# A change to a kernel

A Trainium2 kernel in raw Bass. Each change is traced through the code before it is run; then its result is given, and at the end why.

## The inputs

From the reference program:

~~~python
kernel_name = 'mk_lm_tower_d1_tok_ids768_r4_bd8a55'
~~~

The reference program's inputs, by name, type and shape:

~~~text
x: int32 [16, 128]
itok_BS_0_15: int32 [16, 128]
itok_BS_0_3: int32 [16, 128]
itok_BS_0_9999: int32 [16, 128]
itok_BS_0_2047: int32 [16, 128]
fside_BS_age_tau: float32 [16, 128]
fside_BS_delays_tau: float32 [16, 128]
L0_tok_word_table: float32 [8000, 192]
L0_tok_modalities_table: float32 [16, 192]
L0_tok_seg_table: float32 [4, 192]
L0_tok_npi_table: float32 [2500, 192]
L0_tok_posi_table: float32 [512, 192]
L0_tok_age_w: float32 [1, 191]
L0_tok_age_b: float32 [191]
L0_tok_age_w0: float32 [1, 1]
L0_tok_age_b0: float32 [1]
L0_tok_delay_w: float32 [1, 191]
L0_tok_delay_b: float32 [191]
L0_tok_delay_w0: float32 [1, 1]
L0_tok_delay_b0: float32 [1]
L0_tok_ln_gamma: float32 [192]
L0_tok_ln_beta: float32 [192]
L0_attn_qkv_w: float32 [576, 192]
L0_attn_qkv_b: float32 [576]
L0_attn_proj_w: float32 [192, 192]
L0_attn_proj_b: float32 [192]
L0_attn_q_norm_w: float32 [16]
L0_attn_k_norm_w: float32 [16]
L0_ffn_ln_w: float32 [192]
L0_ffn_w_router: float32 [192, 16]
L0_ffn_wi: float32 [16, 192, 768]
L0_ffn_wo: float32 [16, 768, 192]
~~~

## The kernel

This version passes the check below. Parts that the changes do not touch are left out, as marked.

~~~python
from contextlib import ExitStack
import concourse.bass as bass
from concourse import mybir
F32 = mybir.dt.float32
BF16 = mybir.dt.bfloat16
I32 = mybir.dt.int32
U32 = mybir.dt.uint32
ALU = mybir.AluOpType
ACT = mybir.ActivationFunctionType
AX = mybir.AxisListType.X
P = 128
NSEQ = 16
D = 192
HALF = D // 2
HEADS = 12
HD = D // HEADS
GROUPS = 3
CHUNKS = HEADS // GROUPS
HPAD = 32
NE = 16
# ... lines 21 to 23 left out
SLOTS = NSEQ * CAP
BT = P // 2
SPLIT = SLOTS // BT
NLISTS = NE * SPLIT
# ... lines 28 to 31 left out
WCOL = WI_COLS + WO_COLS
# ... lines 33 to 37 left out
NPAIR = NSEQ // 2
NBLK = NSEQ * P // BT + NE
# ... lines 40 to 50 left out
ARENA_FIRST = 9
WCOL_SPARE = 3968
def tower_kernel(nc, t, out):
    assert NBLK == 48 and NTILE == 24
    ctx = ExitStack()
    with ctx:
# ... lines 57 to 59 left out
        def sem(name):
            if name not in sems:
                sems[name] = ctx.enter_context(nc.semaphore("s_" + name))
            return sems[name]
        weights = sb("weights", [P, NE * WCOL])
        w_by_expert = weights[:, :].rearrange("p (e c) -> p e c", e=NE)
# ... lines 66 to 74 left out
        arena = carver(weights, ARENA_FIRST * WCOL, NE * WCOL)
        share_a = carver(shared, 0, SHARED)
        share_b = carver(shared, 0, SHARED)
        tau_rows = arena(WCOL)[0:4, 0:NSEQ * P]
        xn = [arena(D) for _ in range(2)]
        xT_pair = arena(4 * P)
        xT = [xT_pair[:, u * 2 * P:(u + 1) * 2 * P] for u in range(2)]
        squares = [arena(2 * HEADS * (HD + 1)).rearrange("p (h d) -> p h d", d=HD + 1) for _ in range(2)]
        qk_pad = [arena(2 * HEADS * HPAD) for _ in range(2)]
        turned = arena(4 * CHUNKS * P)
# ... lines 85 to 91 stand in the diff
        oT = [arena(2 * P) for _ in range(2)]
        pvT = [share_a(HEADS * HPAD) for _ in range(2)]
        nT = oT
        probs_pair = share_a(2 * HEADS * P)
        probsT = [probs_pair[:, u * HEADS * P:(u + 1) * HEADS * P] for u in range(2)]
        waves = [probs_pair[:, k * 4 * D:(k + 1) * 4 * D].rearrange("p (u f) -> p u f", u=2) for k in range(4)]
        wqkv = share_a(2 * 3 * D)[0:HALF + 1, :].rearrange("p (k f) -> p k f", k=2)
        wproj = share_a(2 * D)[0:HALF + 1, :].rearrange("p (k f) -> p k f", k=2)
        w_now = [[share_b(WCOL) for _ in range(2)] for _ in range(2)]
        warm = share_a(256)
        share_a(768)
        eq = share_a(NSEQ * NE).rearrange("p (n e) -> p n e", e=NE)
        bases = share_a(NSEQ * NE).rearrange("p (n e) -> p n e", e=NE)
        rank_a, rank_b, rank_c = (share_a(8 * NE).rearrange("p (n e) -> p n e", e=NE) for _ in range(3))
        chosen = share_a(2 * P)[:, 0:8 * NE // 2].bitcast(BF16).rearrange("p (n e) -> p n e", e=NE)
# ... lines 107 to 113 stand in the diff
        x2 = [share_a(D) for _ in range(2)]
        o_sb = [share_a(D) for _ in range(2)]
        hid = share_b(FF)
        hidT = share_b(FC * P)
        res = [share_b(D) for _ in range(2)]
        gT = share_b(2 * P)
        grow = [share_b(ROW) for _ in range(4)]
        ident = sb("ident", [P, P])
        identb = sb("identb", [P, 3, P], BF16)
        guard16 = [sb(f"guard16{u}", [P, GW], BF16) for u in range(2)]
        guardT = [sb(f"guardT{u}", [GW, P], BF16) for u in range(2)]
        wrout = sb("wrout", [HALF, 2, NE])
# ... lines 126 to 128 left out
        ids = sb("ids", [P, NSEQ, 4], I32)
        pair_table = shared[0:MODAL_V * SEG_V, 0:2 * D]
        rawid = shared[:, 2 * D:2 * D + 5 * NSEQ].bitcast(I32).rearrange("p (k n) -> p k n", k=5)
        wrapped = shared[:, 2 * D + 5 * NSEQ:2 * D + 10 * NSEQ].rearrange("p (k n) -> p k n", k=5)
# ... lines 133 to 135 left out
        expert_iota = sb("expert_iota", [P, NE])
        token_iota = sb("token_iota", [P, NSEQ])
        pair_small = sb("small", [P, 2, 160])
        small = [pair_small[:, u, :] for u in range(2)]
        ms_qk = sb("ms_qk", [P, 2, 2 * HEADS])
        rs_qk = sb("rs_qk", [P, 2, 2 * HEADS])
        nr_qk = sb("nr_qk", [P, 2, 2 * HEADS])
        slots = sb("slot_i", [P, NSEQ], I32)
        tokens = sb("tokens", [P, NSEQ], I32)
        rev_iota = sb("rev_iota", [P, NE])
        lens = sb("lens", [P, 5, NSEQ])
        lasts = sb("lasts", [P, 5, NSEQ])
        total = sb("total", [P, NE])
# ... lines 149 to 160 left out
        banks = ctx.enter_context(nc.psum_tensor("psum", [P, 8, 512], F32))
        psum = [banks[:, 4 * u:4 * u + 4, :] for u in range(2)]
        psum_s = banks[:, 0:3, :]
        psum_t = banks[:, 3, :]
        psum_q = [banks[:, 4 + u, :] for u in range(2)]
        psum_m = [banks[:, 6 + u, :] for u in range(2)]
# ... lines 167 to 174 left out
        rows = nc.dram_tensor("token_rows", [NSEQ * P, ROW], F32).ap()
# ... lines 176 to 179 left out
        def seqs(i):
            return [(u, 2 * i + u) for u in range(2)]
        def live(i):
            return not isinstance(i, int) or 0 <= i < NPAIR
        def gathered(n):
            return sem(f"gathered{n % 4}")
# ... lines 186 to 196 stand in the diff
            for i in range(NPAIR + DEPTH):
                turn(i)
        DEPTH = 4
# ... lines 200 to 205 stand in the diff
        @block.sync
        def _(sp):
            def load(name, dst, src):
                sp.dma_start(dst, src).then_inc(sem(name), 16)
            load("raw_ids", rawid[:, :, :], t["ids"].rearrange("k p n -> p k n"))
            load("pair_parts", pair_table[:, 0:D], t["modal_table"].unsqueeze(1).broadcast_to([MODAL_V, SEG_V, D]))
# ... lines 212 to 215 left out
            sp.wait_ge(sem("pair_sum"), 1)
# ... lines 217 to 223 left out
            sp.wait_ge(sem("zeroed"), 1)
            load("lists0", lists.rearrange("(p q) o -> p (q o)", p=P), no_token)
            def load_expert(e):
                loaded = sem(f"weights{e}")
                for b in range(2):
                    f = slice(b * WI2, (b + 1) * WI2)
                    sp.dma_start(w_by_expert[:, e, f], t["wi"][e][b * D2:b * D2 + P, f]).then_inc(loaded, 16)
                    sp.dma_start(w_by_expert[REST[b], e, FF:WI_COLS],
                                 t["wi"][e][REST_D[b], f]).then_inc(loaded, 16)
                sp.dma_start(w_by_expert[:, e, WI_COLS:WCOL].rearrange("p (k f) -> p k f", k=FC),
                             t["wo"][e].rearrange("(k p) f -> p k f", p=P)).then_inc(loaded, 16)
            def load_expert_at(e):
                at = e * WCOL
                for b in range(2):
                    f = slice(b * WI2, (b + 1) * WI2)
                    sp.dma_start(weights[:, bass.ds(at + b * WI2, WI2)],
                                 t["wi"][bass.ds(e, 1), b * D2:b * D2 + P, f].rearrange("o p f -> p (o f)")).then_inc(sem("weights"), 16)
                    sp.dma_start(weights[REST[b], bass.ds(at + FF, WI2)],
                                 t["wi"][bass.ds(e, 1), REST_D[b], f].rearrange("o p f -> p (o f)")).then_inc(sem("weights"), 16)
                sp.dma_start(weights[:, bass.ds(at + WI_COLS, WO_COLS)].rearrange("p (k f) -> p k f", k=FC),
                             t["wo"][bass.ds(e, 1), :, :].rearrange("o (k p) f -> p (o k) f", p=P)).then_inc(sem("weights"), 16)
            def store_and_load(i, experts):
                for u, n in seqs(i):
                    sp.wait_ge(sem("out0"), n + 1)
                    sp.dma_start(rows[bass.ds(n * P, P), :], row[u]).then_inc(sem("out_plain"), 16)
                    sp.dma_start(out[bass.ds(n * P, P), :], x2[u]).then_inc(sem("out_plain"), 16)
                for e in experts:
                    load_expert_at(e)
            sp.wait_ge(sem("xn"), 2)
            for e in range(EARLY):
                load_expert_at(e)
            for i in range(ARENA_FIRST - EARLY):
                store_and_load(i, [i + EARLY])
                if i == 1:
                    sp.wait_ge(sem("p_time"), NPAIR)
                    load_expert(ARENA_FIRST)
                if i == 3:
                    load_expert(13)
# ... lines 262 to 273 stand in the diff
            sp.wait_ge(sem("scattered0"), 16 * (NTILE // 2))
            sp.wait_ge(sem("scattered1"), 16 * (NTILE // 2))
        @block.gpsimd
        def _(pool):
            nc.gpsimd.memset(ident[:, :], 0.0).then_inc(sem("g"), 1)
            nc.gpsimd.memset(identb[:, :, :], 1.0).then_inc(sem("g"), 1)
# ... lines 280 to 282 left out
            nc.gpsimd.affine_select(out=identb[:, 2, :], in_=identb[:, 2, :], compare_op=ALU.is_equal, fill=0.0,
                                    base=0, pattern=[[-1, P]], channel_multiplier=1).then_inc(sem("ident"), 1)
            nc.gpsimd.affine_select(out=identb[:, 0, :], in_=identb[:, 0, :], compare_op=ALU.is_ge, fill=0.0,
                                    base=0, pattern=[[1, P]], channel_multiplier=-1).then_inc(sem("ident"), 1)
            nc.gpsimd.memset(mhalf[:, :, :], -0.5).then_inc(sem("g"), 1)
            nc.gpsimd.iota(expert_iota[:, :], [[1, NE]], base=0, channel_multiplier=0,
                           allow_small_or_imprecise_dtypes=True).then_inc(sem("ident"), 1)
            nc.gpsimd.iota(token_iota[:, :], [[P, NSEQ]], base=0, channel_multiplier=1,
# ... lines 291 to 295 left out
            nc.gpsimd.iota(rev_iota[:, :], [[-1, NE]], base=NE, channel_multiplier=0,
# ... lines 297 to 299 left out
            def gather_terms(i, parts):
                for k in parts:
                    if k == 3 and i == 0:
                        pool.wait_ge(sem("pair_stored"), 16)
                    for u, n in seqs(i):
                        G.indirect_dma_start(
                            out=terms[i][:, k, u, :], out_offset=None, in_=tables[k],
# ... lines 307 to 313 stand in the diff
                        out=words[i % 2][:, u, :], out_offset=None, in_=tables[0],
                        in_offset=bass.IndirectOffsetOnAxis(ap=ids[:, n, 0:1], axis=0),
                    ).then_inc(gathered(n), 16)
            def gather_rest(i):
                pool.wait_ge(sem("timed"), i + 1)
                for u, n in seqs(i):
                    G.indirect_dma_start(
                        out=h_all[:, n * D:(n + 1) * D], out_offset=None, in_=tables[1],
                        in_offset=bass.IndirectOffsetOnAxis(ap=ids[:, n, 1:2], axis=0), compute_op=ALU.add,
                    ).then_inc(added(n), 16)
                for u, n in seqs(i):
                    pool.wait_ge(gathered(n), gathered_before(n) + 16)
                    G.indirect_dma_start(
                        out=words[i % 2][:, u, :], out_offset=None, in_=tables[2],
                        in_offset=bass.IndirectOffsetOnAxis(ap=ids[:, n, 2:3], axis=0), compute_op=ALU.add,
                    ).then_inc(gathered(n), 16)
                for u, n in seqs(i):
                    pool.wait_ge(added(n), added_before(n) + 16)
                    G.indirect_dma_start(
                        out=h_all[:, n * D:(n + 1) * D], out_offset=None, in_=tables[3],
                        in_offset=bass.IndirectOffsetOnAxis(ap=ids[:, n, 3:4], axis=0), compute_op=ALU.add,
                    ).then_inc(added(n), 16)
# ... lines 336 to 338 left out
            def p1(i):
                power(i, (MV + 1, RSTD1), "var1", "rstd1")
            def p2(i):
                if i:
                    pool.wait_ge(sem("xn"), 2 * i)
                power(i, (MV2 + 1, RSTD2), "var2", "rstd2")
# ... lines 345 to 352 left out
            def enlist(n):
                if n == 0:
                    pool.wait_ge(sem("lists0"), 16)
                    pool.wait_ge(sem("halves"), 4)
                pool.wait_ge(sem("slots"), batch_of(n) + 1)
                G.indirect_dma_start(
                    out=lists, out_offset=bass.IndirectOffsetOnAxis(ap=slots[:, n:n + 1], axis=0),
# ... lines 360 to 377 stand in the diff
                        enlist(n)
                if t == 10:
                    for n in range(11, NSEQ):
                        enlist(n)
# ... lines 382 to 398 stand in the diff
                pool.wait_ge(sem("blk_entry"), 1)
                G.indirect_dma_start(
                    out=blk_token[:, q:q + 1], out_offset=None, in_=lists,
                    in_offset=bass.IndirectOffsetOnAxis(ap=blk_entry[:, q:q + 1], axis=0),
                ).then_inc(sem(f"blk_token{q % 4}"), 16)
            def gather_rows(q):
# ... lines 405 to 409 left out
            def scatter(q):
                pool.wait_ge(sem("res"), q + 1)
                G.indirect_dma_start(
                    out=out, out_offset=bass.IndirectOffsetOnAxis(ap=oidx[q % 2][:, :], axis=0),
                    in_=res[q % 2], in_offset=None, bounds_check=NSEQ * P - 1, oob_is_err=False,
# ... lines 415 to 417 left out
            pool.wait_ge(sem("out_plain"), 32 * (NSEQ - 2))
# ... lines 419 to 432 left out
        def _(act):
# ... lines 434 to 436 left out
            def rounded(p):
                act.wait_ge(sem("p_time"), p + 1)
                freed(act, sem("timed"), p - 3)
                S.activation(waves[p % 4], time_ps[p % 3][:, :, 0:2 * D], ACT.Identity, bias=round_up[:, 0:1]).then_inc(sem("rounded"), 1)
            def sines(p):
                act.wait_ge(sem("fraction"), p + 1)
                S.activation(waves[p % 4], waves[p % 4], ACT.Sin, scale=TWO_PI_BELOW).then_inc(sem("sin"), 1)
            def xn_in(i):
                act.wait_ge(sem("nmr2"), i + 1)
                freed(act, sem("p_xT"), i)
                for u, n in seqs(i):
                    normalize(xn[u], h_all[:, n * D:(n + 1) * D], u, RSTD2, NMR2).then_inc(sem("xn"), 1)
            def xT_in(i):
# ... lines 450 to 453 left out
                S.copy(xT_pair[0:HALF, :], psum_t[0:HALF, :]).then_inc(sem("xT"), 1)
            def squared(i, u):
                act.wait_ge(sem(f"p_qk{u}"), i + 1)
                freed(act, sem(f"ssq{u}"), i)
                S.activation(squares[u][:, :, 0:HD], psum_q[u][:, 0:2 * D].rearrange("p (h d) -> p h d", d=HD), ACT.Square).then_inc(sem(f"sq{u}"), 1)
            def values(i):
# ... lines 460 to 462 left out
                S.copy(v_pair.rearrange("p (h d) -> p h d", d=HPAD)[:, :, 0:HD],
                       psum_t[:, 0:2 * D].rearrange("p (h d) -> p h d", d=HD)).then_inc(sem("v"), 1)
            def kT_in(i, u):
                act.wait_ge(sem(f"p_kT{u}"), i + 1)
                freed(act, sem(f"p_sT{u}"), i)
                S.copy(kT[u][0:GW, :], (psum_t, psum_q[1])[u][0:GW, :]).then_inc(sem(f"kT{u}"), 1)
            def qT_in(i, u):
# ... lines 470 to 473 left out
                S.activation(qT[u][0:GW, :], (psum_q[0], psum_t)[u][0:GW, :], ACT.Copy, scale=qk_scale[0:GW, 0:1]).then_inc(sem(f"qT{u}"), 1)
            def guard_in(i, u):
                act.wait_ge(sem(f"p_guardT{u}"), i + 1)
                freed(act, sem(f"p_sT{u}"), i)
                S.activation(guardT[u][:, :], psum_q[u][0:GW, 0:P], ACT.Copy, scale=-1.0).then_inc(sem(f"guardT{u}"), 1)
# ... lines 479 to 482 left out
            def pv_in(i, u):
# ... lines 484 to 489 left out
                S.copy(pvT[u], psum_m[u][:, 0:HEADS * HPAD]).then_inc(sem(f"pvT{u}"), 1)
            def oT_in(i, u):
                act.wait_ge(sem(f"p_oT{u}"), i + 1)
                freed(act, sem(f"p_logit{u}"), i)
                S.copy(oT[u][0:HALF, :], psum_m[u][0:HALF, 2 * P:4 * P]).then_inc(sem(f"oT{u}"), 1)
            def nT_in(i, u):
                act.wait_ge(sem(f"p_nT{u}"), i + 1)
                act.wait_ge(sem(f"p_y{u}"), i + 1)
                S.copy(nT[u][0:HALF, :], psum_m[u][0:HALF, 2 * P:4 * P]).then_inc(sem(f"nT{u}"), 1)
# ... lines 499 to 502 left out
            def exp_logits(i, u):
                act.wait_ge(sem("eq"), 2 * i + 2)
                S.activation(cols(small[u], EXPS, NE), psum_m[u][:, LG:LG + NE], ACT.Exp,
                             bias=cols(small[u], NEGTOP, 1), scale=cols(small[u], RSTD3 + 1, 1), accum_out=cols(small[u], ZSUM, 1)).then_inc(sem(f"zsum{u}"), 1)
            def act_turn(t):
                if live(t - 3):
                    oT_in(t - 3, 0)
                if live(t - 2):
                    kT_in(t - 2, 1)
                if live(t - 3):
                    oT_in(t - 3, 1)
# ... lines 514 to 520 stand in the diff
                    nT_in(t - 3, 0)
# ... lines 522 to 527 stand in the diff
                    guard_in(t - 2, 1)
                if live(t - 3):
                    exp_logits(t - 3, 0)
# ... lines 531 to 540 stand in the diff
                if live(t - 2):
                    pv_in(t - 2, 1)
                if live(t - 1):
                    qT_in(t - 1, 0)
                    kT_in(t - 1, 0)
# ... lines 546 to 558 stand in the diff
            def turn_rows(q):
                act.wait_ge(sem("b_gT"), q + 1)
                S.copy(gT, psum[0][:, 2, 0:2 * P]).then_inc(sem("gT"), 1)
            def relu(q):
                act.wait_ge(sem("b_hid"), q + 1)
                S.activation(hid.rearrange("p (b c) -> p b c", b=2), hid_ps, ACT.Relu).then_inc(sem("hid"), 1)
            def turn_hid(q):
                act.wait_ge(sem("b_hidT"), q + 1)
                S.copy(hidT, hidT_ps).then_inc(sem("hidT"), 1)
            for u, n in seqs(NPAIR - 1):
                act.wait_ge(sem("base"), n + 1)
                act.wait_ge(sem("normed"), n + 1)
                act.wait_ge(sem("rp"), NPAIR)
                act.dma_start(rows[n * P:(n + 1) * P, :], row[u]).then_inc(sem("rows_last"), 16)
            for u, n in seqs(NPAIR - 1):
# ... lines 574 to 586 left out
        def _(dve):
# ... lines 588 to 606 left out
            V.scalar_tensor_tensor(ids[:, :, 3], wrapped[:, 3, :], float(SEG_V), wrapped[:, 4, :], ALU.mult, ALU.add).then_inc(sem("ids"), 1)
            dve.wait_ge(sem("time"), 32)
            V.tensor_scalar(time_w[:, 0:2 * D], time_w[:, 0:2 * D], 1.0 / TWO_PI, None, ALU.mult).then_inc(sem("time_w"), 1)
            dve.wait_ge(sem("pair_parts"), 32)
            V.tensor_tensor(pair_table[:, 0:D], pair_table[:, 0:D], pair_table[:, D:2 * D], ALU.add).then_inc(sem("pair_sum"), 1)
            V.memset(no_token, 0).then_inc(sem("zeroed"), 1)
# ... lines 613 to 629 stand in the diff
                dve.wait_ge(sem("timed"), i + 1)
                for k in range(2):
                    dve.wait_ge(sem("plain"), 4 * i + k + 1)
                    dve.wait_ge(sem("plain"), 4 * i + 2 + k)
                    V.tensor_tensor(h, h, x[:, 2 * k, :, :], ALU.add).then_inc(sem("plain"), 1)
            def word_rows(i):
                for u, n in seqs(i):
                    dve.wait_ge(gathered(n), gathered_before(n) + 32)
                    dve.wait_ge(added(n), added_before(n) + 32)
                h = h_all[:, 2 * i * D:2 * (i + 1) * D].rearrange("p (u d) -> p u d", u=2)
                V.tensor_tensor(h, h, words[i % 2], ALU.add).then_inc(sem("plain"), 1)
# ... lines 641 to 674 left out
            def h_of(u, n):
                return h_all[:, bass.ds(n * D, D)]
            def es(i):
                dve.wait_ge(sem("plain"), plain_at(i))
                freed(dve, sem("h"), 2 * i)
                variance(i, h_of, STATS, MV, "1")
                with_eps(MV, LN_EPS, "var1")
                for u, n in seqs(i):
                    h = h_of(u, n)
                    V.scalar_tensor_tensor(h, h, cols(small[u], MV, 1), gamma_bc, ALU.subtract, ALU.mult).then_inc(sem("centred"), 1)
            def ed(i):
                dve.wait_ge(sem("rstd1"), i + 1)
                dve.wait_ge(sem("centred"), 2 * i + 2)
                for u, n in seqs(i):
                    h = h_of(u, n)
                    V.scalar_tensor_tensor(h, h, cols(small[u], RSTD1, 1), beta_bc, ALU.mult, ALU.add).then_inc(sem("h"), 1)
            def st2(i):
                dve.wait_ge(sem("h"), 2 * i + 2)
                freed(dve, sem("nmr2"), i)
                variance(i, h_of, STATS, MV2, "2")
                with_eps(MV2, NORM_EPS, "var2")
            def sh2(i):
                dve.wait_ge(sem("rstd2"), i + 1)
                freed(dve, sem("xn"), 2 * i)
                V.scalar_tensor_tensor(both(NMR2), both(MV2), -1.0, both(RSTD2), ALU.mult, ALU.mult).then_inc(sem("nmr2"), 1)
# ... lines 700 to 723 left out
            def mu(i, u):
# ... lines 725 to 728 left out
                V.tensor_tensor(qk_pad[u].rearrange("p (h d) -> p h d", d=HPAD)[:, :, 0:HD],
                                psum_q[u][:, 0:2 * D].rearrange("p (h d) -> p h d", d=HD),
                                rs_qk[:, u, :].unsqueeze(2).broadcast_to([P, 2 * HEADS, HD]), ALU.mult).then_inc(sem(f"qk{u}"), 1)
            def gd(i, u):
                dve.wait_ge(sem(f"p_guard{u}"), i + 1)
                freed(dve, sem(f"p_guardT{u}"), i)
                V.tensor_reduce(guard16[u][:, :].rearrange("p (g c) -> p g c", c=HPAD)[:, :, 0:CHUNKS],
                                psum_s.rearrange("p g (c m) -> p g c m", m=P), AX,
                                ALU.max).then_inc(sem(f"guard{u}"), 1)
            def od(i, u):
                pv = psum_m[u][:, 0:HEADS * HPAD].rearrange("p (h d) -> p h d", d=HPAD)
                dve.wait_ge(sem(f"p_pvback{u}"), i + 1)
                freed(dve, sem(f"p_oT{u}"), i)
                V.reciprocal(cols(small[u], RSUM, HEADS), pv[:, :, HD]).then_inc(sem("rsum"), 1)
                dve.wait_ge(sem("rsum"), 2 * i + u + 1)
                V.tensor_tensor(o_sb[u].rearrange("p (h d) -> p h d", d=HD), pv[:, :, 0:HD],
                                cols(small[u], RSUM, HEADS).unsqueeze(2).broadcast_to([P, HEADS, HD]),
                                ALU.mult).then_inc(sem(f"o{u}"), 1)
            def rs(i, u):
                dve.wait_ge(sem(f"p_y{u}"), i + 1)
                freed(dve, sem("base"), 2 * i)
                V.tensor_tensor(h1[u], psum_m[u][:, 0:D], h_of(u, 2 * i + u), ALU.add).then_inc(sem("h1"), 1)
# ... lines 751 to 769 left out
            def cm(i):
                for u, n in seqs(i):
                    dve.wait_ge(sem(f"p_logit{u}"), i + 1)
                    V.max(cols(small[u], TOP, 8), psum_m[u][:, LG:LG + NE]).then_inc(sem("top"), 1)
# ... lines 774 to 776 left out
                for u, n in seqs(i):
                    V.tensor_scalar(eq[:, n, :], psum_m[u][:, LG:LG + NE], cols(small[u], TOP, 1), None, ALU.is_equal).then_inc(sem("eq"), 1)
# ... lines 779 to 796 left out
            def first_of(b):
# ... lines 798 to 801 left out
                rank_step(V.tensor_tensor(key, eq[:, first:first + count, :], rev_iota[:, :].unsqueeze(1).broadcast_to([P, count, NE]), ALU.mult))
                rank_step(V.tensor_reduce(best, key, AX, ALU.max))
                V.tensor_tensor(chosen[:, 0:count, :], key, best.unsqueeze(2).broadcast_to([P, count, NE]), ALU.is_equal).then_inc(sem("chosen"), 1)
# ... lines 805 to 807 left out
            def place(b):
                first, count = BATCHES[b]
                a, c, best, at, split, col = ranks(b)
                prio, tot = (psum_m[1][:, k * P:k * P + count * NE].rearrange("p (n e) -> p n e", e=NE) for k in range(2))
# ... lines 812 to 815 left out
                for k in range(count):
                    n = first + k
                    dve.wait_ge(sem("bases"), n + 1)
                    to = bases[:, n + 1, :] if n + 1 < NSEQ else total[:, :]
                    V.scalar_tensor_tensor(to, tot[:, k, :], float(CAP), bases[:, n, :], ALU.min, ALU.add).then_inc(sem("bases"), 1)
            def slot(b):
# ... lines 822 to 828 left out
                rank_step(V.tensor_tensor(c, list_edge[:, :].unsqueeze(1).broadcast_to([P, count, SPLIT]), at.unsqueeze(2).broadcast_to([P, count, SPLIT]), ALU.is_lt))
                rank_step(V.tensor_reduce(split, c, AX, ALU.add))
                rank_step(V.scalar_tensor_tensor(at, at, float(NLISTS), col, ALU.mult, ALU.add))
                rank_step(V.scalar_tensor_tensor(at, split, 1.0 - BT * NLISTS, at, ALU.mult, ALU.add))
                assert ranked[0] == RANK_STEPS * (b + 1)
                V.tensor_scalar(slots[:, first:first + count], at, float(SPLIT * NE - NLISTS), None, ALU.add).then_inc(sem("slots"), 1)
# ... lines 835 to 841 stand in the diff
                if live(t - 4):
                    cc(t - 4)
                if live(t - 2):
                    sqr(t - 2, 1)
                    hn(t - 2)
                    mu(t - 2, 0)
                if live(t - 4):
# ... lines 849 to 864 stand in the diff
                    rs(t - 3, 1)
# ... lines 866 to 877 stand in the diff
                    if t - 3 in (3, 6, 7):
                        first_of(batch_of(2 * (t - 3)))
            ones()
            blanks()
            fraction(0)
            fraction(1)
            add_times(0)
            fraction(2)
# ... lines 886 to 909 stand in the diff
            def planned(ins):
                steps[0] += 1
                ins.then_inc(sem("plan"), 1)
                dve.wait_ge(sem("plan"), steps[0])
            dve.wait_ge(sem("bases"), NSEQ + 1)
            dve.wait_ge(sem("halves"), 4)
            big, big2 = (shared[:, 4608 + 512 * k:4608 + 512 * k + NTILE * NE].rearrange("p (j e) -> p j e", e=NE) for k in range(2))
            nb, cum, ones = (cols(plan, a, NE) for a in (16, 32, 48))
            nth, ej, before, within, length, late = (cols(plan, 112 + 32 * a, NTILE) for a in range(6))
            over_k = shared[:, 5632:5632 + NE * SPLIT].rearrange("p (e k) -> p e k", k=SPLIT)
            def over(v):
                return v.unsqueeze(1).broadcast_to([P, NTILE, NE])
            planned(V.memset(ones, 1.0))
            planned(V.scalar_tensor_tensor(over_k, total[:, :].unsqueeze(2).broadcast_to([P, NE, SPLIT]), BT + 0.5,
                                           list_edge[:, :].unsqueeze(1).broadcast_to([P, NE, SPLIT]), ALU.add, ALU.is_gt))
            planned(V.tensor_reduce(nb, over_k, AX, ALU.add))
            planned(V.tensor_tensor_scan(cum, ones, nb, 0.0, ALU.mult, ALU.add))
            planned(V.tensor_scalar(nth, blk_idx[:, :], 1.0, cum[:, NE - 1:NE], ALU.add, ALU.min))
            planned(V.tensor_tensor(big, over(cum), nth.unsqueeze(2).broadcast_to([P, NTILE, NE]), ALU.is_lt))
# ... lines 929 to 936 left out
            def take_weights(q, part):
# ... lines 938 to 940 left out
                for e in range(max(2 * q, ARENA_FIRST), min(2 * q + 2, NE)):
# ... lines 942 to 945 left out
            def columns(q):
                return [dve.value_load(blk_col[k * BT:k * BT + 1, q:q + 1], min_val=0, max_val=(NE - 1) * WCOL) for k in range(2)]
# ... lines 948 to 961 left out
            planned(V.tensor_tensor(big, over(expert_iota[:, :]), ej.unsqueeze(2).broadcast_to([P, NTILE, NE]), ALU.is_equal))
# ... lines 963 to 980 left out
        def _(pe):
            T = nc.tensor
            def halves(dst, src, done):
                T.transpose(dst(0), src[:, 0:HALF], ident[:, :])
                T.transpose(dst(1), src[:, HALF:D], ident[:, :]).then_inc(sem(done), 1)
            def over_d(dst, xt, w, start, width, bias):
                k1 = HALF + 1 if bias else HALF
                T.matmul(dst, xt[0:HALF, 0:P], w[0:HALF, 0, start:start + width], start=True, stop=False)
                return T.matmul(dst, xt[0:k1, P:2 * P], w[0:k1, 1, start:start + width], start=False, stop=True)
            def k_pad(u):
                return qk_pad[u][:, HEADS * HPAD:]
            def tx(i):
                pe.wait_ge(sem("xn"), 2 * i + 2)
                freed(pe, sem("qT1"), i)
                for u in range(2):
                    T.transpose(psum_t[0:HALF, u * 2 * P:u * 2 * P + P], xn[u][:, 0:HALF], ident[:, :])
                    last = T.transpose(psum_t[0:HALF, u * 2 * P + P:(u + 1) * 2 * P], xn[u][:, HALF:D], ident[:, :])
                last.then_inc(sem("p_xT"), 1)
            def qk(i, u):
                pe.wait_ge(sem("xT"), i + 1)
                if i == 0:
                    pe.wait_ge(sem("linear"), 6)
                    pe.wait_ge(sem("const"), 16 * N_CONST)
                freed(pe, sem(f"guardT{u}"), i)
                over_d(psum_q[u][:, 0:2 * D], xT[u], wqkv, 0, 2 * D, True).then_inc(sem(f"p_qk{u}"), 1)
            def vv(i):
                pe.wait_ge(sem("xT"), i + 1)
                over_d(psum_t[:, 0:D], xT[0], wqkv, 2 * D, D, True)
                over_d(psum_t[:, D:2 * D], xT[1], wqkv, 2 * D, D, True).then_inc(sem("p_v"), 1)
            def tk(i, u):
# ... lines 1011 to 1013 left out
                for c in range(CHUNKS):
                    last = T.transpose((psum_t, psum_q[1])[u][0:GW, c * P:(c + 1) * P], k_pad(u)[:, c * GW:(c + 1) * GW], ident[:, :])
                last.then_inc(sem(f"p_kT{u}"), 1)
            def tq(i, u):
# ... lines 1018 to 1020 left out
                for c in range(CHUNKS):
                    last = T.transpose((psum_q[0], psum_t)[u][0:GW, c * P:(c + 1) * P], qk_pad[u][:, c * GW:(c + 1) * GW], ident[:, :])
                last.then_inc(sem(f"p_qT{u}"), 1)
            def gs(i, u):
                pe.wait_ge(sem(f"kT{u}"), i + 1)
                pe.wait_ge(sem(f"qT{u}"), i + 1)
                if i == 0:
                    pe.wait_ge(sem("linear"), NPAIR)
# ... lines 1029 to 1032 left out
                for h in range(HEADS):
                    c, g = divmod(h, GROUPS)
                    rows_ = slice(g * HPAD, (g + 1) * HPAD)
                    last = T.matmul(psum_s[:, g, c * P:(c + 1) * P], qT[u][rows_, c * P:(c + 1) * P],
                                    kT[u][rows_, c * P:(c + 1) * P], start=True, stop=True)
                last.then_inc(sem(f"p_guard{u}"), 1)
            def tg(i, u):
                pe.wait_ge(sem(f"guard{u}"), i + 1)
                T.matmul(psum_q[u][0:GW, 0:P], guard16[u][:, :], identb[:, 2, :], start=True, stop=True).then_inc(sem(f"p_guardT{u}"), 1)
            def sT(i, u):
                pe.wait_ge(sem(f"guard{u}"), i + 1)
                for h in range(HEADS):
                    c, g = divmod(h, GROUPS)
                    rows_ = slice(g * HPAD, (g + 1) * HPAD)
                    T.matmul(psum_s[:, g, c * P:(c + 1) * P], kT[u][rows_, c * P:(c + 1) * P],
                             qT[u][rows_, c * P:(c + 1) * P], start=c == 0, stop=False)
            def sub(i, u):
                pe.wait_ge(sem(f"guardT{u}"), i + 1)
                for h in range(HEADS):
                    c, g = divmod(h, GROUPS)
                    at, rows_ = g * HPAD + c, slice(g * HPAD, g * HPAD + CHUNKS)
                    last = T.matmul(psum_s[:, g, c * P:(c + 1) * P], identb[rows_, 2, at:at + 1].broadcast_to([CHUNKS, P]),
                                    guardT[u][rows_, :], start=False, stop=c == CHUNKS - 1)
                last.then_inc(sem(f"p_sT{u}"), 1)
            def at(i, u):
# ... lines 1058 to 1066 left out
                for h in range(HEADS):
                    c, g = divmod(h, P // HPAD)
                    cut = (h % GROUPS * CHUNKS + h // GROUPS) * P
                    last = T.matmul(psum_m[u][g * HPAD:(g + 1) * HPAD, c * P:(c + 1) * P], v_aug[u][:, h * HPAD:(h + 1) * HPAD],
                                    probsT[u][:, cut:cut + P], start=True, stop=True)
                last.then_inc(sem(f"p_pv{u}"), 1)
            def tp(i, u):
                pe.wait_ge(sem(f"pvT{u}"), i + 1)
                for c in range(HEADS * HPAD // P):
                    last = T.transpose(psum_m[u][:, c * P:(c + 1) * P], pvT[u][:, c * P:(c + 1) * P], ident[:, :])
                last.then_inc(sem(f"p_pvback{u}"), 1)
            def to(i, u):
                pe.wait_ge(sem(f"o{u}"), i + 1)
                halves(lambda k: psum_m[u][0:HALF, (2 + k) * P:(3 + k) * P], o_sb[u], f"p_oT{u}")
            def pr(i, u):
                pe.wait_ge(sem(f"oT{u}"), i + 1)
                over_d(psum_m[u][:, 0:D], oT[u], wproj, 0, D, True).then_inc(sem(f"p_y{u}"), 1)
            def tn(i, u):
                pe.wait_ge(sem("normed"), 2 * i + u + 1)
                pe.wait_ge(sem("h1"), 2 * i + 2)
                halves(lambda k: psum_m[u][0:HALF, (2 + k) * P:(3 + k) * P], row[u], f"p_nT{u}")
            def lg(i, u):
                pe.wait_ge(sem(f"nT{u}"), i + 1)
                over_d(psum_m[u][:, LG:LG + NE], nT[u], wrout, 0, NE, False).then_inc(sem(f"p_logit{u}"), 1)
            def place(b):
                first, count = BATCHES[b]
                pe.wait_ge(sem("chosen"), b + 1)
                pe.wait_ge(sem("zsum1"), (first + count) // 2)
# ... lines 1095 to 1121 stand in the diff
                if t - 3 in (3, 6, 7):
                    place(batch_of(2 * (t - 3)))
                if live(t - 1):
                    qk(t - 1, 1)
                if live(t - 2):
                    sub(t - 2, 1)
                    at(t - 2, 0)
                if live(t - 1):
                    vv(t - 1)
# ... lines 1131 to 1136 stand in the diff
                if live(t - 2):
                    tp(t - 2, 1)
                    to(t - 2, 0)
                if live(t - 1):
                    gs(t - 1, 0)
                    tk(t - 1, 1)
                    tq(t - 1, 1)
            pe.wait_ge(sem("round_up"), 1)
            warm16 = warm.bitcast(BF16)
            for k in range(10):
                T.matmul(psum_t[:, :], warm16[:, 0:P], warm16[:, :], start=True, stop=True)
            pe.wait_ge(sem("time_w"), 2)
            for p in range(NPAIR):
                freed(pe, sem("linear"), p - 2)
                for u, n in seqs(p):
                    last = T.matmul(time_ps[p % 3][:, u, 0:2 * D + 1], tau_rows[0:4, n * P:(n + 1) * P], time_w[0:4, :], start=True, stop=True)
# ... lines 1153 to 1158 stand in the diff
            def turn_rows(q):
                pe.wait_ge(sem(f"rows{q % 4}"), 16 * (q // 4 + 1))
                g, to = grow[q % 4], psum[0][:, 2, :]
                T.transpose(to[:, 0:P], g[:, 0:P], ident[:, :])
                T.transpose(to[:, P:2 * P], g[:, D2:D], ident[:, :]).then_inc(sem("b_gT"), 1)
            def hidden(q):
                pe.wait_ge(sem("gT"), q + 1)
                pe.wait_ge(sem("wi_now"), 2 * q + 2)
                for b in range(2):
                    for k in range(2):
                        T.matmul(hid_ps[k * BT:(k + 1) * BT, b, :], gT[:, b * P + k * BT:b * P + (k + 1) * BT],
                                 w_now[q % 2][k][:, b * WI2:(b + 1) * WI2], start=True, stop=False)
                for b in range(2):
                    for k in range(2):
                        at = (1 - b) * P + k * BT
                        last = T.matmul(hid_ps[k * BT:(k + 1) * BT, b, :], gT[REST[b], at:at + BT],
                                        w_now[q % 2][k][REST[b], FF:WI_COLS], start=False, stop=True)
                last.then_inc(sem("b_hid"), 1)
            def turn_hid(q):
                pe.wait_ge(sem("hid"), q + 1)
                for c in range(FC):
                    last = T.transpose(hidT_ps[:, c * P:(c + 1) * P], hid[:, c * P:(c + 1) * P], ident[:, :])
                last.then_inc(sem("b_hidT"), 1)
            def output(q):
                pe.wait_ge(sem("hidT"), q + 1)
                pe.wait_ge(sem("wo_now"), 2 * q + 2)
                freed(pe, sem("res"), q - 1)
                for c in range(FC):
                    for k in range(2):
# ... lines 1188 to 1193 stand in the diff
                if q + 1 < NTILE:
                    turn_rows(q + 1)
                turn_hid(q)
                if q + 1 < NTILE:
                    hidden(q + 1)
                output(q)
def kernel(**inputs):
# ... lines 1201 to 1215 left out
    arrays = {
        "ids": np.stack([x.T for x in ids]),
# ... lines 1218 to 1227 left out
        "qkv_wT": np.concatenate([a["L0_attn_qkv_w"].T, a["L0_attn_qkv_b"][None]]),
        "proj_wT": np.concatenate([a["L0_attn_proj_w"].T, a["L0_attn_proj_b"][None]]),
# ... lines 1230 to 1238 left out
    out = nc.dram_tensor("tower_out", [NSEQ * P, D], F32, kind="ExternalOutput").ap()
    tower_kernel(nc, t, out)
    r = run_bass_kernel_spmd(nc, [arrays], core_ids=[0])
    return r.results[0]["tower_out"].reshape(NSEQ, P, D)
~~~

## The check

Each version is built for the chip and then run in the instruction-level simulator with its race detector on. The run must end, and the outputs must be finite and agree with the reference within bounds. A version can fail by a data race, a semaphore race, a deadlock, NaN or inf, wrong values, a read of memory that it has not written, or a refusal by the build. The simulator fills memory that was never written with NaN and refuses most reads of bytes that still belong to an earlier tile.

## Change 1, to the kernel above

~~~diff
--- before.py
+++ after.py
@@ -85,7 +85,8 @@
         kT, qT = ([turned[:, (2 * k + u) * CHUNKS * P:(2 * k + u + 1) * CHUNKS * P] for u in range(2)] for k in range(2))
         terms_0 = turned[:, 0:8 * D].rearrange("p (k u d) -> p k u d", k=4, u=2)
         words = [arena(2 * D).rearrange("p (u d) -> p u d", u=2) for _ in range(2)]
-        arena(WCOL_SPARE - 4 * D - 2 * 2 * HEADS)
+        terms_2, terms_3 = (arena(8 * D).rearrange("p (k u d) -> p k u d", k=4, u=2) for _ in range(2))
+        arena(WCOL_SPARE - 20 * D - 2 * 2 * HEADS)
         v_pair = arena(2 * HEADS * HPAD)
         v_aug = [v_pair[:, u * HEADS * HPAD:(u + 1) * HEADS * HPAD] for u in range(2)]
         h_all = arena(NSEQ * D)
@@ -107,7 +108,7 @@
         rank_max, rank_at, rank_split, rank_col = (share_a(8) for _ in range(4))
         terms_1 = share_a(8 * D).rearrange("p (k u d) -> p k u d", k=4, u=2)
         share_a(4 * WCOL - 5376 - 1024 - 2 * NSEQ * NE - 3 * 8 * NE - 2 * P - 32 - 8 * D)
-        terms = (terms_0, terms_1)
+        terms = (terms_0, terms_1, terms_2, terms_3, terms_1)
         row_pair = share_a(2 * ROW).rearrange("p (u c) -> p u c", u=2)
         row = [row_pair[:, u, :] for u in range(2)]
         h1 = [share_a(D) for _ in range(2)]
@@ -186,11 +187,11 @@
         def added(n):
             return sem(f"added{n % 4}")
         def gathered_before(n):
-            return 0 if n < 4 else 32 + 32 * (n // 4)
+            return 64 * (n // 4) if n < 12 else 160 + 32 * (1 - n // 2 % 2)
         def added_before(n):
-            return 32 * (n // 4 - 1)
+            return 32 * (n // 14)
         def plain_at(i):
-            return 4 * i + 4 if i < 2 else 7 + i
+            return 4 * i + 4 if i < PLAIN else 3 * PLAIN + 1 + i
         def batch_of(n):
             return [b for b, (first, count) in enumerate(BATCHES) if first <= n < first + count][0]
         def turns(turn):
@@ -200,6 +201,7 @@
         EARLY = 3
         assert ARENA_FIRST - EARLY == NPAIR - 2
         N_CONST = 6
+        PLAIN = 5
         LG = 0
         RANK_STEPS = 12
         block = ctx.enter_context(nc.Block())
@@ -262,12 +264,13 @@
             store_and_load(NPAIR - 2, [])
             sp.wait_ge(sem("p_sT0"), NPAIR)
             sp.wait_ge(sem("p_sT1"), NPAIR)
-            for e in (10, 11, 12):
+            for e in (10, 11):
                 load_expert(e)
             sp.wait_ge(sem("p_logit0"), NPAIR)
             sp.wait_ge(sem("p_logit1"), NPAIR)
-            load_expert(NE - 2)
-            load_expert(NE - 1)
+            sp.wait_ge(sem("rows2"), 16)
+            for e in (12, NE - 2, NE - 1):
+                load_expert(e)
             sp.wait_ge(sem("out_plain"), 32 * (NSEQ - 2))
             sp.wait_ge(sem("rows_last"), 32)
             sp.wait_ge(sem("out_last"), 32)
@@ -307,7 +310,7 @@
                             in_offset=bass.IndirectOffsetOnAxis(ap=ids[:, n, k:k + 1], axis=0),
                         ).then_inc(gathered(n), 16)
             def gather_words(i):
-                if i >= 4:
+                if i - 2 >= PLAIN:
                     pool.wait_ge(sem("plain"), plain_at(i - 2))
                 for u, n in seqs(i):
                     G.indirect_dma_start(
@@ -360,18 +363,18 @@
                     in_=tokens[:, n:n + 1], in_offset=None, bounds_check=BT * NLISTS - 1, oob_is_err=False,
                 ).then_inc(sem("listed"), 16)
             def pool_turn(t):
-                if 2 <= t and live(t):
+                if 3 <= t and live(t):
                     p1(t)
-                if 2 <= t and live(t + 2):
+                if 3 <= t and live(t + 2):
                     gather_words(t + 2)
                 if t == 10:
                     for n in range(8, 11):
                         enlist(n)
                 if live(t - 3):
                     p3(t - 3)
-                if 2 <= t and live(t):
+                if 3 <= t and live(t):
                     p2(t)
-                if 2 <= t and live(t + 2):
+                if 3 <= t and live(t + 2):
                     gather_rest(t + 2)
                 if t == 7:
                     for n in range(8):
@@ -382,17 +385,19 @@
             pool.wait_ge(sem("g"), 3)
             pool.wait_ge(sem("ids"), 2)
             gather_terms(0, (0, 1, 2, 3))
-            gather_terms(1, (0, 1))
+            gather_terms(1, (0, 1, 2))
             p1(0)
-            gather_terms(1, (2,))
+            gather_terms(1, (3,))
             p2(0)
-            gather_terms(1, (3,))
-            gather_words(2)
-            gather_rest(2)
+            gather_terms(2, (0, 1, 2, 3))
             p1(1)
-            gather_words(3)
+            gather_terms(3, (0,))
             p2(1)
-            gather_rest(3)
+            gather_terms(3, (1, 2, 3))
+            p1(2)
+            gather_terms(4, (0, 1))
+            p2(2)
+            gather_terms(4, (2, 3))
             turns(pool_turn)
             pool.wait_ge(sem("listed"), 16 * NSEQ)
             def list_tile(q):
@@ -514,7 +519,12 @@
                 if live(t - 2):
                     guard_in(t - 2, 0)
                     qT_in(t - 2, 1)
+                if t == 3:
+                    xn_in(2)
+                if live(t - 2):
                     exp_scores(t - 2, 0)
+                if t == 2:
+                    xn_in(1)
                 if live(t - 1):
                     xT_in(t - 1)
                 if live(t - 3):
@@ -522,6 +532,8 @@
                     nT_in(t - 3, 1)
                     base_row(t - 3, 0)
                     base_row(t - 3, 1)
+                if t == 1:
+                    sines(6)
                 if live(t - 1):
                     squared(t - 1, 0)
                 if live(t - 2):
@@ -531,10 +543,12 @@
                     exp_logits(t - 3, 1)
                 if live(t - 1):
                     squared(t - 1, 1)
+                if t == 1:
+                    sines(7)
                 if live(t - 2):
                     exp_scores(t - 2, 1)
                     pv_in(t - 2, 0)
-                if live(t) and t:
+                if live(t) and t > 2:
                     xn_in(t)
                 if live(t - 1):
                     values(t - 1)
@@ -546,13 +560,14 @@
             act.wait_ge(sem("round_up"), 1)
             S.activation(cols(small[0], ZSUM + 1, 1), warm[:, 0:1], ACT.Sin)
             act.wait_ge(sem("round_up"), 2)
-            for p in range(NPAIR):
+            for p in range(6):
                 rounded(p)
-                if p == NPAIR - 1:
-                    xn_in(0)
                 if p:
                     sines(p - 1)
-            sines(NPAIR - 1)
+            rounded(6)
+            rounded(7)
+            xn_in(0)
+            sines(5)
             turns(act_turn)
             hid_ps = psum[0][:, 0:2, 0:WI2]
             hidT_ps = psum[1][:, 0:2, :].rearrange("p b c -> p (b c)")[:, 0:FC * P]
@@ -613,17 +628,18 @@
             def fraction(p):
                 dve.wait_ge(sem("rounded"), p + 1)
                 V.scalar_tensor_tensor(waves[p % 4], waves[p % 4], ROUND, time_ps[p % 3][:, :, 0:2 * D], ALU.subtract, ALU.subtract, reverse1=True).then_inc(sem("fraction"), 1)
-            def add_times(p):
                 h = h_all[:, 2 * p * D:2 * (p + 1) * D].rearrange("p (n d) -> p n d", n=2)
                 dve.wait_ge(sem("fraction"), p + 1)
                 V.tensor_copy(h[:, :, T2V:D], time_ps[p % 3][:, :, 2 * D:2 * D + 1]).then_inc(sem("linear"), 1)
+            def add_times(p):
+                h = h_all[:, 2 * p * D:2 * (p + 1) * D].rearrange("p (n d) -> p n d", n=2)
                 dve.wait_ge(sem("sin"), p + 1)
                 x = waves[p % 4]
                 V.tensor_tensor(h[:, :, 0:T2V], x[:, :, 0:T2V], x[:, :, D:D + T2V], ALU.add).then_inc(sem("timed"), 1)
             def plain_rows(i):
                 x = terms[i]
                 for u, n in seqs(i):
-                    dve.wait_ge(gathered(n), 64)
+                    dve.wait_ge(gathered(n), gathered_before(n) + 64)
                 for k in (0, 2):
                     V.tensor_tensor(x[:, k, :, :], x[:, k, :, :], x[:, k + 1, :, :], ALU.add).then_inc(sem("plain"), 1)
                 h = h_all[:, 2 * i * D:2 * (i + 1) * D].rearrange("p (u d) -> p u d", u=2)
@@ -835,7 +851,7 @@
             def dve_turn(t):
                 if live(t - 2):
                     sqr(t - 2, 0)
-                if live(t - 1) and t > 1:
+                if live(t - 1) and t > 3:
                     sh2(t - 1)
                 if t - 4 in (3, 6, 7):
                     place(batch_of(2 * (t - 4)))
@@ -849,16 +865,37 @@
                     un(t - 4)
                 if live(t - 2):
                     mu(t - 2, 1)
+                if t == 2:
+                    add_times(5)
+                    plain_rows(1)
+                    es(1)
+                    gd(0, 0)
+                    ed(1)
+                    st2(1)
+                    add_times(6)
+                    sh2(1)
+                    add_times(7)
+                    gd(0, 1)
+                    plain_rows(2)
+                    es(2)
+                if t == 3:
+                    ed(2)
+                    st2(2)
+                    gd(1, 0)
+                    sh2(2)
                 if live(t - 3):
                     od(t - 3, 0)
                 if t - 4 in (3, 6, 7):
                     slot(batch_of(2 * (t - 4)))
-                if live(t) and t > 1:
-                    word_rows(t)
+                if live(t) and t > 2:
+                    if t < PLAIN:
+                        plain_rows(t)
+                    else:
+                        word_rows(t)
                     es(t)
                 if live(t - 3):
                     od(t - 3, 1)
-                if live(t - 2):
+                if live(t - 2) and t > 3:
                     gd(t - 2, 0)
                 if live(t - 3):
                     rs(t - 3, 0)
@@ -866,12 +903,12 @@
                     st3(t - 3)
                     nm3(t - 3)
                     v3(t - 3)
-                if live(t) and t > 0:
+                if live(t) and t > 2:
                     ed(t)
                     st2(t)
                 if live(t - 3):
                     sc3(t - 3)
-                if live(t - 2):
+                if live(t - 2) and t > 2:
                     gd(t - 2, 1)
                 if live(t - 3):
                     cm(t - 3)
@@ -886,24 +923,19 @@
             add_times(1)
             fraction(3)
             add_times(2)
+            fraction(4)
+            add_times(3)
             plain_rows(0)
             es(0)
-            fraction(4)
-            add_times(3)
             ed(0)
             st2(0)
             fraction(5)
-            add_times(4)
             sh2(0)
             fraction(6)
-            add_times(5)
             fraction(7)
-            add_times(6)
-            add_times(7)
+            add_times(4)
             constants()
             scale_in()
-            plain_rows(1)
-            es(1)
             dve.wait_ge(sem("ones"), 11)
             turns(dve_turn)
             steps = [0]
@@ -1095,27 +1127,44 @@
                 onehot = chosen[:, 0:count, :].rearrange("p n e -> p (n e)")
                 T.matmul(psum_m[1][:, 0:count * NE], identb[:, 0, :], onehot, start=True, stop=True)
                 T.matmul(psum_m[1][:, P:P + count * NE], identb[:, 1, :], onehot, start=True, stop=True).then_inc(sem("p_place"), 1)
+            def keep_m(u, start, n):
+                for _ in range(n):
+                    T.matmul(psum_m[u][:, start:start + P], identb[:, 1, :], identb[:, 0, :], start=True, stop=True)
+            def keep_t(n):
+                for _ in range(n):
+                    T.matmul(psum_t[:, :], warm16[:, 0:P], warm16[:, :], start=True, stop=True)
             def pe_turn(t):
+                if t == 7:
+                    keep_m(1, 3 * P, 16)
+                if t == 10:
+                    keep_t(6)
                 if live(t - 3):
                     to(t - 3, 1)
                     pr(t - 3, 0)
                     pr(t - 3, 1)
+                if t == 2:
+                    keep_m(0, P, 20)
                 if live(t - 2):
                     tg(t - 2, 0)
                     sT(t - 2, 0)
                     sub(t - 2, 0)
                 if live(t - 1):
                     tx(t - 1)
+                if t == 10:
+                    keep_t(6)
                 if live(t - 3):
                     tn(t - 3, 0)
                     tn(t - 3, 1)
                 if live(t - 2):
+                    keep_m(0, P, 8)
                     gs(t - 2, 1)
                 if live(t - 3):
                     lg(t - 3, 0)
                     lg(t - 3, 1)
                 if live(t - 1):
                     qk(t - 1, 0)
+                if t in (2, 9):
+                    keep_m(0, P, 16)
                 if live(t - 2):
                     tg(t - 2, 1)
                     sT(t - 2, 1)
@@ -1131,6 +1180,8 @@
                 if live(t - 2):
                     at(t - 2, 1)
                     tp(t - 2, 0)
+                if t == 1:
+                    keep_m(0, P, 24)
                 if live(t - 1):
                     tq(t - 1, 0)
                     tk(t - 1, 0)
@@ -1153,6 +1204,7 @@
                 last.then_inc(sem("p_time"), 1)
             pe.wait_ge(sem("ident"), 8)
             pe.wait_ge(sem("ones"), 5)
+            keep_t(10)
             turns(pe_turn)
             hid_ps = psum[0][:, 0:2, 0:WI2]
             hidT_ps = psum[1][:, 0:2, :].rearrange("p b c -> p (b c)")[:, 0:FC * P]
@@ -1188,6 +1240,8 @@
                         last = T.matmul(psum[q % 2][k * BT:(k + 1) * BT, 3, 0:D], hidT[:, c * P + k * BT:c * P + (k + 1) * BT],
                                         w_now[q % 2][k][:, WI_COLS + c * D:WI_COLS + (c + 1) * D], start=c == 0, stop=c == FC - 1)
                 last.then_inc(sem("b_y"), 1)
+            pe.wait_ge(sem("listed"), 16 * NSEQ)
+            keep_t(15)
             turn_rows(0)
             hidden(0)
             for q in range(NTILE):
~~~

### Trace

1. Hunks in order.
   - Arena: `terms_2, terms_3` are carved out of the filler, and `terms` gets five entries, with pair 4 on `terms_1`.
   - `gathered_before`, `added_before`, `plain_at` are recounted, with `PLAIN = 5`.
   - SP: expert 12 is loaded later, behind a wait on `rows2`.
   - Pool: pairs 1 to 4 become plain term gathers, and `pool_turn` starts word gathers at t = 3.
   - ACT: `sines(6)`, `sines(7)`, `xn_in(1)` and `xn_in(2)` move into turns.
   - DVE: the `linear` copy moves into `fraction`, and `add_times` and `plain_rows` move into turns 2 and 3.
   - PE: `keep_m` writes `psum_m[u]` (bank 6+u). `keep_t` writes bank 3 and reads `warm16`. They run at start, in turns and after `listed`.

2. Arena sum. With the 768-wide FF, `WCOL = WI_COLS + WO_COLS` is 2304. From expert 10: xn 384, xT 512, squares 816, qk_pad 1536, turned 2048, words 768, giving 6064. Adding 3072 gives 9136, and the filler 3968 - 3840 - 48 = 80 gives 9216 = 4 × 2304. `v_pair` still starts at expert 14. `terms_2` spans experts 12 and 13, and `terms_3` lies in 13.

3. Does `load_expert(13)` at SP i = 3 overwrite live terms? It follows `sp.wait_ge(sem("out0"), n + 1)` with n = 7, and pair 3's output is built from `plain_rows(3)`. Both term tiles have been read by then. Closed by that wait.

4. Is `terms_1` refilled too early? `gather_terms(4, (0, 1))` follows `p1(2)`, which takes "var1" of `es(2)`. `es(2)` waits `plain` ≥ 12, after `plain_rows(1)` ended at 8. Closed.

5. Counts.
   - `gathered`: pairs 0, 2, 4 share parity. n = 8 gives 128; n = 10 gives 128 (pairs 1, 3); n = 12 gives 192; n = 14 gives 160 = 128 + 32. All right.
   - `added`: n = 10 and 12 give 0, and n = 14 gives 32. Right.
   - `plain`: five pairs make 20; `plain_at(5)` = 21. `gather_words(7)` waits 21, so `words[1]` is free. Right.

6. Could the start deadlock? `rounded(7)` needs `timed` about 4, and `add_times(3)` now comes before `plain_rows(0)`. `add_times(3)` needs `sin` 4 from `sines(3)`, issued after `rounded(4)`. `xn_in(0)` needs `sh2(0)`, which follows `fraction(5)`, fed by `rounded(5)`. `add_times(6)` in DVE turn 2 needs `sines(6)` of ACT turn 1. No cycle in the printed lines.

7. Could SP hang on `rows2`? The gather of tile 2 needs token lists and stored rows, and SP issues its stores before this wait. The Pool's order of scatters is left out, but tiles 0 and 1 are not seen to need expert 12. No fault shown.

8. `keep_m(1, 3 * P, 16)` at t = 7. On PE it follows the end of turn 6: `tp(4, 1)`, which increments `p_pvback1` and writes bank 7, then `to(4, 0)`, then `gs(5, 0)`, `tk(5, 1)`, `tq(5, 1)`. DVE's `od(4, 1)` waits `p_pvback1` and then reads `psum_m[1][:, 0:384]`. Is that read finished before `keep_m`? The first PE wait on its result is `pe.wait_ge(sem(f"o{u}"), i + 1)` in `to(4, 1)`, which comes after `keep_m`. Nothing printed makes `keep_m` wait for it.
   The columns 384:512 are disjoint from 0:384, but the bank is the same in all four quadrants. The Trainium skill's PSUM page says that TensorE writing while VectorE accesses one bank × quadrant is a collision even at disjoint columns. That is a PSUM bank conflict.

9. `keep_m(0, P, 8)` in each turn with `live(t - 2)`, at t = 3. It follows `tn(0, 0)`, which increments `p_nT0`. `nT_in(0, 0)` then reads `psum_m[0][0:HALF, 256:512]` on ACT. PE's next wait for that is in `lg(0, 0)`, `pe.wait_ge(sem(f"nT{u}"), i + 1)`, after `keep_m` and after `gs`. So bank 6 is written by PE and read by ACT with nothing between them. It recurs each middle turn. The same conflict, in a second place.

10. `keep_m(0, P, 24)` at t = 1 on bank 6. Time rows used six banks (three entries of two), and `fraction(6)` and `fraction(7)` may read them late. The definition of `time_ps` is left out, so this stays open. The waits in front are only `xn`, `xT`, `const` and `linear` ≥ 6, while 8 is waited for in `gs` afterwards.

11. `keep_t(15)` after `listed`. It reads `warm16`. In `share_a`: pvT 768, probs 3072, wqkv 1152, wproj 384, so `warm` starts at 5376 and ends at 5632. `big2` is `shared` 5120 to 5504, since NTILE × NE = 384, and `w_now[1][0]` is 4608 to 6912. The bytes are shared.
    Is there an order? The DVE plan waits `bases` and `halves`. PE waits `listed`, which hangs on `slots`, before the plan in DVE order. Nothing from PE after `keep_t(15)` gates the plan. The writes to `big2` lie in lines left out. The fill of `w_now[1]` must precede `hidden(1)`, but its waits are left out too. This is a likely read-write race on SBUF.

12. `keep_t(6)` at t = 10 also reads `warm16`. The plan waits `bases` ≥ 17, which needs the last `place` on PE, issued in the same turn after both `keep_t(6)` calls. The Trainium skill's tensor-engine page has matmuls completing in program order, so these reads precede the plan. Closed.

13. Operands of the new matmuls. `identb[:, 1, :]` and `identb[:, 0, :]` are bf16 [128, 128] and ready behind `ident` 8 and `g`. Outputs are 128 or 512 fp32 columns, within one bank. Legal. No new deadlock arises, since they neither wait nor increment.

14. Does filler data damage values? Columns 128:256 of bank 6 after `tn` belong to nothing awaited: `rs` has read 0:192 by then, because `tn` waits `h1` ≥ 2i + 2. At t = 7, columns 384:512 of bank 7 are rewritten by `to(4, 1)` with `start`. So the values would survive where no collision occurs.

15. Weighing. The counts, the arena and the start sequence hold. The unordered bank accesses of steps 8 and 9 follow from printed lines, and the `warm16` overlap of step 11 adds a probable second kind. All are of one class. The forecast is that the race detector reports unordered accesses, probably in an early turn on bank 6; the doubt is how strictly the check treats same-bank, disjoint-column accesses.

Verdict before the run: it fails with a data race (chance of passing: 20 in 100).

### Result

The version failed with a data race.

~~~text
PsumBankConflict: PSUM bank conflict (core 0): PE WRITE(psum) and the earlier DVE READ(psum) both use PSUM bank 6, partitions 0-31, and nothing orders them: the earlier instruction is DVE instruction #73 and engine PE is only synchronized with DVE instructions through #69.
Prior Instruction I-1740 : DVE TensorCopy wait:S[s_fraction]>=8 out=[dt.float32@weights_set+35903:[[36864, 128], [192, 2]]] in=[dt.float32@psum_set+3456:[[4096, 128], [512, 2]]]  update:S[s_linear]++1
Current Instruction I-4220 :  PE Matmult out=[dt.float32@psum_set+3200:[[4096, 128], [1, 128]]] in=[dt.bfloat16@identb_set:[[384, 128], [1, 128]], dt.bfloat16@identb_set+128:[[384, 128], [1, 128]]] start_tensor_calc=True stop_tensor_calc=True tile_size=(128, 128) tile_position=(0, 0) 
~~~

## Trying a fix

The PE write at offset 3200 is bank 6, column 128: `keep_m(0, P, 24)` at t = 1. The DVE read at 3456 is bank 6, column 384; its wait on `s_fraction` for 8 makes it the `linear` copy of `fraction(7)`. `qk` has waited only for `linear` 6; 8 is awaited afterwards, in `gs(0, 0)`. Step 10 left this open. The repair must wait for `linear` 8 before the added matmuls. The same slip stands elsewhere: steps 8 and 9 need `o1` and `nT0`. At t = 9 `keep_m(0, P, 16)` follows `lg(6, 0)`, so `cm(6)` may be reading bank 6, while bank 3 is free once `gs(7, 1)` has waited for `qT1`. The `warm16` reads of step 11 likely race with `big2` and `w_now[1][0]`; constant `identb` avoids both.

~~~diff
--- before.py
+++ after.py
@@ -1133,7 +1133,8 @@
             def keep_t(n):
                 for _ in range(n):
-                    T.matmul(psum_t[:, :], warm16[:, 0:P], warm16[:, :], start=True, stop=True)
+                    T.matmul(psum_t[:, 0:3 * P], identb[:, 1, :], identb[:, :, :].rearrange("p k m -> p (k m)"), start=True, stop=True)
             def pe_turn(t):
                 if t == 7:
+                    pe.wait_ge(sem("o1"), t - 2)
                     keep_m(1, 3 * P, 16)
                 if t == 10:
@@ -1157,4 +1158,6 @@
                     tn(t - 3, 1)
                 if live(t - 2):
+                    if live(t - 3):
+                        pe.wait_ge(sem("nT0"), t - 2)
                     keep_m(0, P, 8)
                     gs(t - 2, 1)
@@ -1164,6 +1167,8 @@
                 if live(t - 1):
                     qk(t - 1, 0)
-                if t in (2, 9):
+                if t == 2:
                     keep_m(0, P, 16)
+                if t == 9:
+                    keep_t(5)
                 if live(t - 2):
                     tg(t - 2, 1)
@@ -1182,4 +1187,5 @@
                     tp(t - 2, 0)
                 if t == 1:
+                    pe.wait_ge(sem("linear"), NPAIR)
                     keep_m(0, P, 24)
                 if live(t - 1):
~~~

Each added wait names the last reader of its bank, and none of those readers depends on PE work behind the wait: `fraction(7)` precedes the DVE turns, `od(4, 1)` needs only `tp(4, 1)`, and `nT_in` precedes everything that `gs(t - 2, 1)` feeds. Bank 3 has no pending reader at the `keep_t` calls. The `identb` view has 384 columns, within one bank. Left-out readers and the reordered start, which the first fault may have hidden, are the remaining risk. Chance of passing: 77 in 100.

The patched version deadlocked.

~~~text
DeadlockException: Deadlock detected!
simulate(): machine quiescent with 11 timeline(s) still parked — deadlock:
  Core 0: DVE waits for PE, PE waits for DVE.
  Core 0: DVE is stuck at I-1903 (EventSemaphore, just before kernel.py:751): s_p_guard0 (Sem232) is 1 and must be >= 2. PE I-4481 (Matmult, kernel.py:1068) would add 1, but comes 14 instructions after I-4465, where PE is stuck; 6 more instructions would add to it.
  Core 0: PE is stuck at I-4465 (Matmult, kernel.py:1016): s_o0 (Sem237) is 0 and must be >= 1. DVE I-1911 (TensorTensor, kernel.py:760) would add 1, but comes 5 instructions after I-1903, where DVE is stuck; 7 more instructions would add to it.
[cut]
~~~

### A second try, on top of the first

The first fault is gone: PE passed `keep_m(0, P, 24)` and ran to `to(0, 0)` at the end of turn 2. A second fault, which the race had hidden, now shows; it comes from the change, not from an added wait. DVE waits for `p_guard0` 2, which is `gd(1, 0)` in the block `t == 3`; `gs(1, 0)` supplies it. PE issues `gs(1, 0)` after `to(0, 0)`, which waits for `o0` 1. That comes from `od(0, 0)`, which DVE issues after `gd(1, 0)`. Before the change `gd(t - 2, 0)` stood after both `od` calls. The repair must put `gd(1, 0)` behind `od(0, 0)`: the regular place, also behind `od(0, 1)`, serves every later turn. `sh2(2)` stays, since it needs only the Pool and `xn` 4. In turn 2 no `od` is live.

~~~diff
--- before.py
+++ after.py
@@ -882,5 +882,4 @@
                     ed(2)
                     st2(2)
-                    gd(1, 0)
                     sh2(2)
                 if live(t - 3):
@@ -896,5 +895,5 @@
                 if live(t - 3):
                     od(t - 3, 1)
-                if live(t - 2) and t > 3:
+                if live(t - 2) and t > 2:
                     gd(t - 2, 0)
                 if live(t - 3):
~~~

`od(0, 0)` now frees `to(0, 0)`, so PE reaches `gs(1, 0)`; `od(0, 1)` frees `to(0, 1)` in turn 3, and `gd(1, 0)` then finds its count. `plain_rows(3)` and `es(3)` stand in between but need only gathers issued before `p1(2)` and earlier DVE work. `xn_in(2)` follows `guard_in(1, 0)` and holds up nothing ahead of `gd(1, 0)`. Turns from 3 on were never completed, so a further race or a wait among left-out lines may still show. Chance of passing: 74 in 100.

The patched version passed the check.

The patched version passed; it was not run on a chip. It cures both reported faults and keeps the fillers, though at t = 9 five matmuls on bank 3 stand in for sixteen on bank 6, and `keep_t` now writes 384 columns in place of 512. Run 1 got past the `linear` wait; the `nT0` and `o1` waits, bank 3 at t = 9 and `identb` were not tested alone, and the `warm16` part rests on left-out lines.

It gives up the early `gd(1, 0)`, and the `nT0` wait holds `gs(t - 2, 1)` behind `nT_in`. From turn 3 on, the eight fillers could perhaps stand in `tn(t - 3, 0)`, after its waits; that was not run.

Forecast 1, "`od(4, 1)` needs only `tp(4, 1)`": it also has `freed(dve, sem("p_oT1"), 4)` and earlier DVE work in front.

## Why change 1 failed

The deciding rule, in the message and the PSUM skill page, is that two engines may not use one bank × quadrant at once, even at disjoint columns. Before the change, the wait for `linear` 8 in `gs(0, 0)` came before `at(0, 0)` first wrote `psum_m` in the turns. A chip does not hold either engine back: an actual overlap raises `PSUM_COLLISION`, and the read mostly gets wrong data. Not run on a chip.

The second fault has another rule: an engine issues in program order, so a wait must not stand ahead of work that the awaited engine needs first. Both `od` calls ahead of `gd` kept to that.

The trace in hindsight. The reported pair is step 10's, which was left open because `time_ps` is not printed. The verdict rested on steps 8 and 9, other bank conflicts that no run reported; the patched version orders both.

Step 6, "No cycle in the printed lines": the first try's run shows one, in turns 2 and 3, and its `gd`, `od`, `to` and `gs` calls are all printed. Step 15, "the start sequence hold", falls with it.

Step 1, "pairs 1 to 4 become plain term gathers" and "`xn_in(1)` and `xn_in(2)` move into turns": pair 1 already used `gather_terms`, so only pairs 2 to 4 change, and `xn_in(1)` and `xn_in(2)` already ran in turns 1 and 2 and now run in turns 2 and 3; `plain_rows(4)` runs in turn 4, outside its "turns 2 and 3".

Step 10, "The waits in front are only `xn`, `xT`, `const` and `linear` ≥ 6": PE also waits `round_up` 1, `time_w` 2, `ident` 8 and `ones` 5 before; the run shows that order reaches only #69.

Step 14, "rewritten by `to(4, 1)` with `start`": `halves` writes only partitions 0 to 95. Its conclusion, "the values would survive where no collision occurs", misses `keep_m(0, P, 24)`: just before the reported copy, the `scalar_tensor_tensor` of `fraction(7)` reads columns 0:384 of the same bank, which include the filler's 128:256. It too comes after #69, so the filler could overwrite its input without any overlap in time.

The result settles step 10 and step 15's same-bank doubt. Steps 7 and 11 leaned on left-out lines; the patched version reads `identb` in place of `warm16`, so the passing run does not show whether step 11's race was real.

To carry over. When filler matmuls are put into a PSUM bank, list the reads and writes that other engines make in the same bank and quadrants, before and after the filler, and check that waits order each of them against it, whatever columns it writes. When a waiting call is moved earlier on one engine, check that the awaited engine can reach the increment without work that now stands behind that wait.
